# A change to a kernel

A Trainium2 kernel in raw Bass. Each change is traced through the code before it is run; then its result is given, and at the end why.

## The inputs

From the reference program:

~~~python
kernel_name = 'mk_gnn_resnorm_d2_gnn_r8_33d477'
~~~

The reference program's inputs, by name, type and shape:

~~~text
x: float32 [384, 1024]
src: int32 [6528]
dst: int32 [6528]
edge_type_5: int32 [6528]
edge_type_8: int32 [6528]
L0_gnn_edge_type_weights: float32 [4]
L0_gnn_wq: float32 [1024, 1024]
L0_gnn_bq: float32 [1024]
L0_gnn_wk: float32 [1024, 1024]
L0_gnn_bk: float32 [1024]
L0_gnn_wv: float32 [1024, 1024]
L0_gnn_bv: float32 [1024]
L0_gnn_wiq: float32 [1024, 1024]
L0_gnn_biq: float32 [1024]
L0_gnn_wik: float32 [1024, 1024]
L0_gnn_bik: float32 [1024]
L0_gnn_wiv: float32 [1024, 1024]
L0_gnn_biv: float32 [1024]
L0_gnn_wo: float32 [1024, 1024]
L0_gnn_bo: float32 [1024]
L1_gnn_weight: float32 [8, 1024, 1024]
L1_gnn_root: float32 [1024, 1024]
L1_gnn_bias: float32 [1024]
L1_gnn_w_gate: float32 [2048, 1024]
L1_gnn_b_gate: float32 [1024]
~~~

## The kernel

This version passes the check below. Parts that the changes do not touch are left out, as marked.

~~~python
import concourse.bass as bass
from concourse import mybir
from contextlib import ExitStack
F32 = mybir.dt.float32
F32R = mybir.dt.float32r
BF16 = mybir.dt.bfloat16
F16 = mybir.dt.float16
I32 = mybir.dt.int32
ALU = mybir.AluOpType
ACT = mybir.ActivationFunctionType
AX = mybir.AxisListType
P = 128
N = 384
NT = N // P
D = 1024
KT = D // P
H = 16
DH = D // H
E = 6528
EC = E // P
R = 8
EPS = 1e-5
HALF = 512
UNIT = KT * P
RING = 4
U_F1 = 0
U_F2 = 3 * KT
U_V2 = 5 * KT
U_WO = 6 * KT
U_ROOT = 7 * KT
U_REL = 8 * KT
U_GX = U_REL + R * KT
U_GU = U_GX + KT
UNITS = U_GU + KT
XC = 4
WARM_UP = 20
LATE = 26
EARLY_GROUPS = ((0, 5), (5, 10), (10, 15), (15, 20), (20, LATE))
LATE_GROUPS = ((26, 31), (31, 36), (36, 41), (41, 46), (46, EC))
COUNT_GROUPS = EARLY_GROUPS + LATE_GROUPS
FIND_FROM = 3
ALONE = 4
BEHIND_UNITS = 2
RELS = 16
LATER = 256.0
EXACT = 4096.0
PAIRS = NT * N
PLACES = R * PAIRS
ABSENT = -1e30
SCORE_SCALE = 1.0 / (DH ** 0.5)
PAIRED = H // 2 * NT
SLOTS = 8
SUMS = 16
TURN = 4
WEIGH = 5
TAKE = WEIGH + NT
WO_LAST = 3
SCORE_BEHIND = (6, 8, 10, 12, 17, 19)
NARROW = 4
EARLY = len(SCORE_BEHIND)
V_BANK = (0, 1, 4, 5, 6, 7)
def build(nc, x_nat, x_t, edges, keys_src, keys_dst, type_w, bias_f, bo, bias, b_gate, weights, out):
    ctx = ExitStack()
    with ctx:
        base = nc.sbuf_base
        base = (base + 31) // 32 * 32
        place = [base]
        def region(size):
            at = place[0]
            place[0] += (size + 31) // 32 * 32
            return at
        def sb(name, cols, dt, at=None, parts=P):
            size = cols * (2 if dt in (BF16, F16) else 4)
            if at is None:
                at = region(size)
            return nc.alloc_sbuf_tensor_at(name, [parts, cols], dt, offset=at)
        raw = sb("raw", RING * UNIT, F32)
        w_hi = sb("w_hi", RING * UNIT, F32R)
        w_lo = sb("w_lo", RING * UNIT, F32R)
        ACTS = KT * N
# ... lines 81 to 92 left out
        nothing = sb("nothing", PAIRS, F32, z1 + 2 * ACTS * 4)
# ... lines 94 to 107 left out
        gated = sb("gated", ACTS, F32, z1 + ACTS * 4)
        fixed = sb("fixed", ACTS, F32, z1 + 2 * ACTS * 4)
        KEY = ACTS // P
# ... lines 111 to 116 left out
        ut_hi = sb("ut_hi", ACTS, F32R, z2)
        ut_lo = sb("ut_lo", ACTS, F32R, z2 + ACTS * 4)
        result = sb("result", ACTS, F32, z2 + 2 * ACTS * 4)
# ... lines 120 to 122 left out
        xt_hi = sb("xt_hi", ACTS, F32R, z3)
        xt_lo = sb("xt_lo", ACTS, F32R, z3 + ACTS * 4)
# ... lines 125 to 141 left out
        C_PAIR, C_PLACE, C_KIND, C_KEY = (i * EC for i in range(4))
# ... lines 143 to 148 left out
        diag = sb("diag", NT, F32)
        mask_value = sb("mask_value", EC, F32)
        kind_value = sb("kind_value", EC, F32)
        most = sb("most", 2, F32)
        counted = sb("counted", 1, I32)
        junk = sb("junk", P, F32)
        bias_col = sb("bias_col", 6 * KT, F32)
        tw = sb("tw", 4, F32)
        tw2 = sb("tw2", 4, F32)
        tw3 = sb("tw3", 4, F32)
        sm = sb("sm", SLOTS + 2 * SUMS, F32)
        stats = sb("stats", NT * 12, F32)
        mv = sb("mv", NT * 2, F32)
        rstd = sb("rstd", NT, F32)
        nhalf = sb("nhalf", NT, F32)
        vare = sb("vare", NT, F32)
        negmean = sb("negmean", NT, F32)
        shift = sb("shift", NT, F32)
        assert place[0] <= nc.sbuf_usable_end, (place[0], nc.sbuf_usable_end)
        bank = [ctx.enter_context(nc.psum_tensor(f"bank{i}", [P, HALF], F32)) for i in range(8)]
        def sem(name):
            return ctx.enter_context(nc.semaphore(name))
        raw_loaded = [sem(f"raw_loaded{j}") for j in range(RING)]
        hi_split = sem("hi_split")
        lo_split = sem("lo_split")
        unit_done = sem("unit_done")
# ... lines 175 to 198 left out
        x_hi = sem("x_hi")
        x_ready = sem("x_ready")
# ... lines 201 to 227 left out
        var_made = sem("var_made")
# ... lines 229 to 243 left out
        x1h_ready = sem("x1h_ready")
        agg_done = sem("agg_done")
        mean_hi_made = sem("mean_hi_made")
        mean_ready = sem("mean_ready")
        u_summed = sem("u_summed")
        u_made = sem("u_made")
        u_turned = sem("u_turned")
        ut_hi_made = sem("ut_hi_made")
        ut_ready = sem("ut_ready")
        tanh_made = sem("tanh_made")
        z_summed = sem("z_summed")
        out_made = sem("out_made")
        stored = sem("stored")
        FIRST_LO = 2
        key_row = nc.dram_tensor("key_row", (1, E), F32, kind="Internal").ap()
        mask_memory = nc.dram_tensor("mask_table", (P * PAIRS + P, 1), F32, kind="Internal")
        mask_table = mask_memory.ap()
        mask_diag = bass.AP(mask_memory, 0, [[PAIRS + 1, P], [N + P, NT]])
        count_table = nc.dram_tensor("count_table", (P * PLACES + P, 1), F32, kind="Internal").ap()
        late_table = nc.dram_tensor("late_table", (P * PAIRS + P, 1), F32, kind="Internal").ap()
        late_image = late_table[0:P * PAIRS, :].rearrange("(p n) a -> p (n a)", p=P)
        mask_image = mask_table[0:P * PAIRS, :].rearrange("(p n) a -> p (n a)", p=P)
        count_image = count_table[0:P * PLACES, :].rearrange("(p n) a -> p (n a)", p=P)
        def pair_row(c):
            return pairs[c // KEY][:, c % KEY * P:(c % KEY + 1) * P]
        def key_at(c0, c1):
            at = 0 if c0 < KEY else KEY
            assert c1 <= KEY or c0 >= KEY
            return keys[0 if c0 < KEY else 1][:, (c0 - at) * P:(c1 - at) * P]
        def pairs_at(c0, c1):
            k = c0 // KEY
            assert (c1 - 1) // KEY == k
            return pairs[k][:, (c0 - k * KEY) * P:(c1 - k * KEY) * P]
        def key_row_of(c):
            return key_at(c, c + 1)
        CNT_BANKS = 2
        def turned(t, half):
            return bank[2 * t + half][:, :].rearrange("p (k n) -> p k n", k=KT // 2)
        def x1t_tile(x1t, t, half):
            return x1t[:, half * (ACTS // 2):(half + 1) * (ACTS // 2)]\
                .rearrange("p (k n) -> p k n", k=KT // 2)[:, :, t * P:(t + 1) * P]
        def score_bank(g, e):
            return bank[(2 if g < NARROW or g % 2 else 0) + e]
        def logit_slot(n):
            n %= SLOTS
            return logit_a[:, n * N:(n + 1) * N] if n < 2 * NT else logit_b[:, (n - 2 * NT) * N:(n - 2 * NT + 1) * N]
        def low_at(n):
            return sm[:, n % SLOTS:n % SLOTS + 1]
        def sum_at(n, wide=1):
            return sm[:, SLOTS + n % SUMS:SLOTS + n % SUMS + wide]
        def inverse_at(n, wide=1):
            return sm[:, SLOTS + SUMS + n % SUMS:SLOTS + SUMS + n % SUMS + wide]
        def pt_slot(pt, n):
            return pt[:, n % (2 * NT) * N:(n % (2 * NT) + 1) * N]
        def turned_tile(n):
            p, j = divmod(n, 2 * NT)
            return p, 1 - j // NT, j % NT
        def prob_tile(g, e):
            return prob[2 * (g // NT % 2) + e][:, g % NT * N:(g % NT + 1) * N]
        block = ctx.enter_context(nc.Block())
        @block.sync
        def _(sp):
            for c in range(XC):
                s = slice(c * ACTS // XC, (c + 1) * ACTS // XC)
                sp.dma_start(xt_raw[:, s], x_t[:, s]).then_inc(x_loaded[c], 16)
                if c == 0:
                    sp.dma_start(raw[:, 0:UNIT], weights[0]).then_inc(raw_loaded[0], 16)
            for j in range(1, RING):
                sp.dma_start(raw[:, j * UNIT:(j + 1) * UNIT], weights[j]).then_inc(raw_loaded[j], 16)
            def load(u, j):
                sp.wait_ge(lo_split, u - RING + 1)
                sp.dma_start(raw[:, j * UNIT:(j + 1) * UNIT],
                             weights[bass.ds(u, 1)].rearrange("a p n -> (a p) n")).then_inc(raw_loaded[j], 16)
            sp.wait_ge(const_made, 9)
            load(RING, 0)
            sp.dma_start(late_image, absent[:, :]).then_inc(late_cleared, 16)
            sp.dma_start(mask_image, absent[:, :]).then_inc(mask_cleared, 16)
            for r in range(R):
                if r % 3 == 0:
                    load(RING + 1 + r // 3, 1 + r // 3)
                sp.dma_start(count_image[:, r * PAIRS:(r + 1) * PAIRS], nothing[:, :]).then_inc(count_cleared, 16)
            with sp.Fori(2, U_WO // RING + 1) as i:
                for j in range(RING):
                    load(i * RING + j, j)
            sp.wait_ge(score_done, PAIRED)
            sp.dma_start(x1[:, :], x_nat).then_inc(xres_loaded, 16)
            sp.wait_ge(logit_made, H * NT)
            sp.dma_start(row_bias[:, :], bo.partition_broadcast(P)).then_inc(bo_loaded, 16)
            with sp.Fori(U_WO // RING + 1, U_ROOT // RING + 1) as i:
                for j in range(RING):
                    load(i * RING + j, j)
            sp.wait_ge(count_sent, 16 * EC)
            sp.dma_start(a_hi[:, :].bitcast(F32), count_image).then_inc(a_loaded, 16)
            with sp.Fori(U_ROOT // RING + 1, U_REL // RING) as i:
                for j in range(RING):
                    load(i * RING + j, j)
            sp.wait_ge(xb_made, 1)
            sp.dma_start(row_bias[:, :], bias.partition_broadcast(P)).then_inc(rb_loaded, 16)
            with sp.Fori(U_REL // RING, U_GU // RING) as i:
                for j in range(RING):
                    load(i * RING + j, j)
            sp.wait_ge(u_made, 2 * NT)
            sp.dma_start(row_bias[:, :], b_gate.partition_broadcast(P)).then_inc(bg_loaded, 16)
            with sp.Fori(U_GU // RING, UNITS // RING) as i:
                for j in range(RING):
                    load(i * RING + j, j)
            for n in range(2 * NT):
                sp.wait_ge(out_made, n + 1)
                sp.dma_start(out[n // 2][:, n % 2 * HALF:(n % 2 + 1) * HALF],
                             result[:, n * HALF:(n + 1) * HALF]).then_inc(stored, 16)
            sp.wait_ge(stored, 16 * 2 * NT)
        @block.gpsimd
        def _(pool):
            g = nc.gpsimd
            g.memset(ident[:, :], 0.0).then_inc(const_made, 1)
            g.memset(ones[:, :], 1.0).then_inc(const_made, 1)
            g.memset(nhalf[:, :], -0.5).then_inc(const_made, 1)
            g.iota(spare_i[:, 0:1], pattern=[[0, 1]], base=P * PAIRS, channel_multiplier=1).then_inc(const_made, 1)
            g.iota(spare_i[:, 1:2], pattern=[[0, 1]], base=P * PLACES, channel_multiplier=1).then_inc(const_made, 1)
            pool.wait_ge(const_made, 5)
# ... lines 364 to 369 left out
            def split_lo(u, j):
                pool.wait_ge(hi_split, u + 1)
                s = slice(j * UNIT, (j + 1) * UNIT)
                g.tensor_tensor(w_lo[:, s], raw[:, s], w_hi[:, s], ALU.subtract).then_inc(lo_split, 1)
            pool.wait_ge(rows_made, 1)
            pool.dma_start(key_row[0, :].rearrange("(c p) -> c p", p=P), erow_f[:, 3 * P:4 * P]).then_inc(rows_stored, 16)
            pool.wait_ge(rows_stored, 16)
            at = 0
            for row in keys:
                pool.dma_start(row[:, :], key_row[0, at:at + row.shape[1]].partition_broadcast(P)).then_inc(keys_loaded, 16)
                at += row.shape[1]
            pool.wait_ge(lo_split, FIRST_LO)
            for j in range(FIRST_LO, RING):
                split_lo(j, j)
            pool.wait_ge(mask_cleared, 16)
            pool.wait_ge(diag_made, 1)
            pool.dma_start(mask_diag, diag[:, :], allow_slow_non_contiguous=True).then_inc(diag_placed, 16)
            def group_start(groups, c):
                return [a for a, _ in groups].index(c) if c in [a for a, _ in groups] else None
            def send_mask(c):
                group = group_start(EARLY_GROUPS, c)
                if group is not None:
                    pool.wait_ge(mask_placed, group + 1)
                if c == 0:
                    pool.wait_ge(diag_placed, 16)
                else:
                    pool.wait_ge(mask_sent, 16 * c)
                g.indirect_dma_start(mask_table, bass.IndirectOffsetOnAxis(ap=place_at[:, c:c + 1], axis=0),
                                     mask_value[:, c:c + 1], None).then_inc(mask_sent, 16)
            def send_late(c):
                group = group_start(LATE_GROUPS, c)
                if group is not None:
                    pool.wait_ge(late_placed, group + 1)
                if c == LATE:
                    pool.wait_ge(late_cleared, 16)
                else:
                    pool.wait_ge(late_sent, 16 * (c - LATE))
                g.indirect_dma_start(late_table, bass.IndirectOffsetOnAxis(ap=place_at[:, c:c + 1], axis=0),
                                     mask_value[:, c:c + 1], None).then_inc(late_sent, 16)
            def send_count(c):
                group = group_start(COUNT_GROUPS, c)
                if group is not None:
                    pool.wait_ge(count_placed, group + 1)
                if c == 0:
                    pool.wait_ge(count_cleared, 16 * R)
                else:
                    pool.wait_ge(count_sent, 16 * c)
                g.indirect_dma_start(count_table, bass.IndirectOffsetOnAxis(ap=place_at[:, EC + c:EC + c + 1], axis=0),
                                     found[:, EC + c:EC + c + 1], None, compute_op=ALU.add).then_inc(count_sent, 16)
# ... lines 419 to 432 left out
            for g_ in range(PAIRED):
                pool.wait_ge(rsum, g_ + 1)
                for e in range(2):
                    g.tensor_scalar(prob_tile(g_, e), prob_tile(g_, e), inverse_at(2 * g_ + e), 1.0, ALU.mult,
                                    ALU.mult).then_inc(prob_ready, 1)
                if g_ < EARLY or g_ % 2:
                    send_count(counted_to)
                    counted_to += 1
            pool.wait_ge(lo_split, U_WO + RING)
            for j in range(RING):
                send_count(counted_to + j)
# ... lines 444 to 446 left out
            def inv_std(n):
                pool.wait_ge(var_made, n + 1)
                t = n % NT
                g.tensor_tensor(rstd[:, t:t + 1], vare[:, t:t + 1], nhalf[:, t:t + 1],
                                ALU.pow).then_inc(rstd_made, 1)
                pool.wait_ge(rstd_made, n + 1)
                g.tensor_tensor(shift[:, t:t + 1], negmean[:, t:t + 1], rstd[:, t:t + 1],
                                ALU.mult).then_inc(shift_made, 1)
            split_lo(U_ROOT, 0)
            inv_std(0)
            split_lo(U_ROOT + 1, 1)
            inv_std(1)
            pool.wait_ge(lo_split, U_ROOT + 3)
            split_lo(U_ROOT + 3, 3)
            inv_std(2)
            with pool.Fori(U_ROOT // RING + 1, UNITS // RING - 1) as i:
                for j in range(RING):
                    split_lo(i * RING + j, j)
            for j in range(RING - 1):
                split_lo(UNITS - RING + j, j)
            for t in range(NT):
                inv_std(NT + t)
        @block.scalar
        def _(act):
            a = nc.scalar
            def split_hi(u, j, i):
                act.wait_ge(raw_loaded[j], 16 * (i + 1))
                s = slice(j * UNIT, (j + 1) * UNIT)
                a.activation(w_hi[:, s], raw[:, s], ACT.Copy).then_inc(hi_split, 1)
            def split_unit(u):
                if u < UNITS:
                    if u >= RING:
                        act.wait_ge(unit_done, u - RING + 1)
                    split_hi(u, u % RING, u // RING)
            act.dma_start(erow_i[:, :], edges).then_inc(edges_loaded, 16)
            act.dma_start(tw[:, :], type_w.partition_broadcast(P)).then_inc(small_loaded, 16)
            act.dma_start(bias_col[:, :], bias_f).then_inc(small_loaded, 16)
            for c in range(XC):
                s = slice(c * ACTS // XC, (c + 1) * ACTS // XC)
                act.wait_ge(x_loaded[c], 16)
                a.activation(xt_hi[:, s], xt_raw[:, s], ACT.Copy).then_inc(x_hi, 1)
                if c == 0:
                    split_unit(0)
# ... lines 490 to 493 left out
            def split_next(first_round, j, lead=0):
                act.wait_ge(raw_loaded[j % RING], (first_round + (j - lead) // RING + 2) * 16)
                s = slice(j % RING * UNIT, (j % RING + 1) * UNIT)
                a.activation(w_hi[:, s], raw[:, s], ACT.Copy).then_inc(hi_split, 1)
            def take_tile(u, j):
                act.wait_ge(unit_done, u + 1)
                a.activation(t1_hi[:, bass.ds(u * N, N)], bank[j % RING][:, 0:N], ACT.Identity,
                             bias=bias_col[:, bass.ds(u, 1)]).then_inc(f_hi, 1)
            def take_pairs(n):
                c0, c1 = (EARLY_GROUPS, LATE_GROUPS)[n % 2][n // 2]
                for a0, a1 in ((c0, min(c1, 2 * KEY)), (max(c0, 2 * KEY), c1)):
                    if a0 < a1:
                        ins = split_pairs(a0, a1)
                ins.then_inc(pairs_made, 1)
            def split_pairs(c0, c1):
                if c0 < KEY < c1:
                    a.activation(pairs_at(c0, KEY), key_at(c0, KEY), ACT.Copy, scale=1.0 / RELS)
                    c0 = KEY
                return a.activation(pairs_at(c0, c1), key_at(c0, c1), ACT.Copy, scale=1.0 / RELS)
# ... lines 513 to 550 left out
            def take_v(t):
                act.wait_ge(*((v_summed, t + 1) if t < NT - 1 else (unit_done, U_WO)))
                for n in (2 * t, 2 * t + 1):
                    a.activation(v2_hi[:, n * HALF:(n + 1) * HALF], bank[V_BANK[n]][:, :], ACT.Copy).then_inc(v_hi, 1)
            def softmax(g):
                if g % NT == 0 and g >= 2 * NT:
                    act.wait_ge(p_turned, 2 * (g - NT))
                for e in range(2):
                    n = 2 * g + e
                    act.wait_ge(logit_made, n + 1)
                    a.activation(prob_tile(g, e), logit_slot(n), ACT.Exp, scale=-1.0, bias=low_at(n),
                                 accum_out=sum_at(n)).then_inc(exp_done, 1)
            def take_pt(u):
                for n in (2 * u, 2 * u + 1):
                    act.wait_ge(p_turned, n + 1)
                    if n >= 2 * NT:
                        act.wait_ge(pv_done, n - 2 * NT + 1)
                    a.activation(pt_slot(pt_hi, n), bank[4 + n % 3][:, 0:N], ACT.Copy).then_inc(pt_hi_made, 1)
            def take_o(p):
                act.wait_ge(pv_done, 2 * NT * (p + 1))
                a.activation(o_hi[:, p * N:(p + 1) * N], bank[7][:, 0:N], ACT.Identity,
                             bias=bias_col[:, 5 * KT + p:5 * KT + p + 1]).then_inc(o_hi_made, 1)
# ... lines 573 to 600 left out
            def apply_norm(n, s, src, done):
                act.wait_ge(shift_made, n + 1)
                t = n % NT
                a.activation(src[:, s], src[:, s], ACT.Identity, scale=rstd[:, t:t + 1],
                             bias=shift[:, t:t + 1]).then_inc(done, 1)
            def take_x1t(t):
                for half in range(2):
                    act.wait_ge(x1_turned, 2 * t + half + 1)
                    a.activation(x1t_tile(x1t_hi, t, half), turned(t, half), ACT.Copy).then_inc(x1t_hi_made, 1)
            def take_counts(n):
                act.wait_ge(cnt_summed, n + 1)
                r = n % R
                a.activation(rcount[:, r * N:(r + 1) * N], bank[6 + r % CNT_BANKS][:, 0:N],
                             ACT.Copy).then_inc(cnt_taken, 1)
# ... lines 615 to 638 left out
            def take_mean(n, k):
                act.wait_ge(mean_scaled, n + 1)
                act.wait_ge(unit_done, n + (U_REL - 1))
                b = k % 2
                a.activation(mean_hi[:, b * N:(b + 1) * N], bank[6 + b][:, 0:N],
                             ACT.Copy).then_inc(mean_hi_made, 1)
            with act.Fori(0, R) as r:
                for k in range(KT):
                    n = r * KT + k
                    take_mean(n, k)
                    act.wait_ge(unit_done, n + U_REL)
                    split_next(r * 2 + U_REL // RING, k + RING - 1, RING)
            act.wait_ge(unit_done, U_GX)
            split_unit(U_GX + RING - 1)
            for k in range(KT):
                act.wait_ge(u_turned, k + 1)
                a.activation(ut_hi[:, k * N:(k + 1) * N], bank[6 + k % 2][:, 0:N],
                             ACT.Copy).then_inc(ut_hi_made, 1)
                if k % 2:
                    split_unit(U_GX + RING + k // 2)
            for t in range(NT):
                s = slice(t * D, (t + 1) * D)
                a.activation(gated[:, s], u_nat[:, s], ACT.Tanh).then_inc(tanh_made, 1)
            for u in range(U_GX + 2 * RING, UNITS):
                split_unit(u)
            for n in range(2 * NT):
                apply_norm(NT + n // 2, slice(n * HALF, (n + 1) * HALF), result, out_made)
        @block.vector
        def _(v):
            d = nc.vector
            chained = [0]
            def after(ins):
                chained[0] += 1
                ins.then_inc(dve, 1)
                v.wait_ge(dve, chained[0])
            d.memset(zeros[:, :], 0.0).then_inc(warm_zeros, 1)
            d.memset(junk[:, :], 0.0).then_inc(f_lo, RING)
            d.memset(rstd[:, :], 0.0).then_inc(mean_ready, 1)
            d.memset(sm[:, :], 0.0).then_inc(same_found, 1)
            def first_lo(u):
                v.wait_ge(hi_split, u + 1)
                s = slice(u * UNIT, (u + 1) * UNIT)
                d.tensor_tensor(w_lo[:, s], raw[:, s], w_hi[:, s], ALU.subtract).then_inc(lo_split, 1)
            def next_lo(u):
                v.wait_ge(lo_split, u)
                v.wait_ge(hi_split, u + 1)
                s = slice(u % RING * UNIT, (u % RING + 1) * UNIT)
                d.tensor_tensor(w_lo[:, s], raw[:, s], w_hi[:, s], ALU.subtract).then_inc(lo_split, 1)
            v.wait_ge(edges_loaded, 16)
            src_row, dst_row, kind_row, rel_row = (erow_i[:, i * P:(i + 1) * P] for i in range(4))
# ... lines 689 to 691 left out
            after(d.scalar_tensor_tensor(pair_f, erow_h[:, :], float(N - P * PAIRS), erow_a[:, :], ALU.mult, ALU.add))
            d.scalar_tensor_tensor(key_f, pair_f, float(RELS), rel_row, ALU.mult, ALU.add).then_inc(rows_made, 1)
            after(d.scalar_tensor_tensor(erow_a[:, :], src_row, float(PLACES), dst_row, ALU.mult, ALU.add))
            after(d.scalar_tensor_tensor(erow_a[:, :], erow_h[:, :], float(N - P * PLACES), erow_a[:, :],
                                         ALU.mult, ALU.add))
            d.scalar_tensor_tensor(place_f, rel_row, float(PAIRS), erow_a[:, :],
                                   ALU.mult, ALU.add).then_inc(rows_made, 1)
            after(d.tensor_scalar(erow_k[:, 0:P], kind_row, 3, None, ALU.add))
            after(d.tensor_scalar(erow_k[:, P:2 * P], erow_k[:, 0:P], 3, None, ALU.bitwise_and))
            d.tensor_copy(kind_f, erow_k[:, P:2 * P]).then_inc(rows_made, 1)
            for c in range(XC):
                s = slice(c * ACTS // XC, (c + 1) * ACTS // XC)
                v.wait_ge(x_hi, c + 1)
                d.tensor_tensor(xt_lo[:, s], xt_raw[:, s], xt_hi[:, s], ALU.subtract).then_inc(x_ready, 1)
                if c == 0:
                    first_lo(0)
            for u in range(1, FIRST_LO):
                first_lo(u)
            v.wait_ge(small_loaded, 32)
            after(d.tensor_scalar(tw3[:, :], tw[:, :], -1.0, None, ALU.mult))
            d.tensor_tensor(tw2[:, :], tw[:, :], tw3[:, :], ALU.min).then_inc(tw_dve, 1)
            v.wait_ge(const_made, 9)
            after(d.tensor_scalar(same[:, :], later[:, :], LATER - 1.0, 1.0, ALU.mult, ALU.add))
            after(d.tensor_copy(spare[:, :], spare_i[:, :]))
            def softplus():
                v.wait_ge(tw_act, 1)
                d.tensor_scalar(tw2[:, :], tw2[:, :], 1.0, None, ALU.add).then_inc(tw_dve, 1)
                v.wait_ge(tw_act, 2)
                v.wait_ge(tw_dve, 2)
                after(d.tensor_scalar(tw3[:, :], tw[:, :], 0.0, None, ALU.max))
                after(d.tensor_tensor(tw3[:, :], tw3[:, :], tw2[:, :], ALU.add))
                after(d.tensor_scalar(tw[:, :], tw3[:, :], 1.0 / SCORE_SCALE, None, ALU.mult))
                d.tensor_scalar(diag[:, :], ones[:, 0:NT], tw[:, 3:4], None, ALU.mult).then_inc(diag_made, 1)
            def take_tile(u):
                v.wait_ge(f_hi, u + 1)
                if u < U_F2:
                    hi, lo = t1_hi[:, u * N:(u + 1) * N], t1_lo[:, u * N:(u + 1) * N]
                else:
                    hi, lo = (t2[:, (u - U_F2) * N:(u - U_F2 + 1) * N] for t2 in (t2_hi, t2_lo))
                d.scalar_tensor_tensor(lo, bank[u % RING][:, 0:N], bias_col[:, u:u + 1], hi,
                                       ALU.add, ALU.subtract).then_inc(f_lo, 1)
            def find_same(row, key, to, n):
                v.wait_ge(same_found, n + 1)
                d.scalar_tensor_tensor(junk[:, :], row, cols[:, key:key + 1], same[:, :], ALU.is_equal, ALU.mult,
                                       accum_out=found[:, to:to + 1]).then_inc(same_found, 1)
            def find_group(k, row, key, group, n, placed):
                c0, c1 = group
                for c in range(c0, c1):
                    find_same(row(c), key + c, k + c, n + c - c0)
                s = slice(k + c0, k + c1)
                v.wait_ge(same_found, 1 + n + c1 - c0)
                after(d.scalar_tensor_tensor(moved[:, s], found[:, s], LATER, to_spare[:, s], ALU.is_ge, ALU.mult))
                d.tensor_tensor(place_at[:, s], moved[:, s], cols[:, s], ALU.add).then_inc(placed, 1)
# ... lines 745 to 784 left out
            def take_v_lo(t):
                for n in (2 * t, 2 * t + 1):
                    s = slice(n * HALF, (n + 1) * HALF)
                    v.wait_ge(v_hi, n + 1)
                    d.tensor_tensor(v2_lo[:, s], bank[V_BANK[n]][:, :], v2_hi[:, s],
                                    ALU.subtract).then_inc(v_ready, 1)
            def logits(g):
                v.wait_ge(score_done, g + 1)
                for e in range(2):
                    n = 2 * g + e
                    if n >= SLOTS:
                        v.wait_ge(exp_done, n - SLOTS + 1)
                    t = g % NT
                    d.tensor_tensor_reduce(logit_slot(n), score_bank(g, e)[:, 0:N], mask[:, t * N:(t + 1) * N],
                                           -SCORE_SCALE, -ABSENT * 10, ALU.add, ALU.min,
                                           low_at(n)).then_inc(logit_made, 1)
            def sums(g):
                v.wait_ge(exp_done, 2 * g + 2)
                d.reciprocal(inverse_at(2 * g, 2), sum_at(2 * g, 2)).then_inc(rsum, 1)
            def take_pt_lo(u):
                for n in (2 * u, 2 * u + 1):
                    v.wait_ge(pt_hi_made, n + 1)
                    d.tensor_tensor(pt_slot(pt_lo, n), bank[4 + n % 3][:, 0:N], pt_slot(pt_hi, n),
                                    ALU.subtract).then_inc(pt_ready, 1)
            def take_o_lo(p):
                v.wait_ge(o_hi_made, p + 1)
                s = slice(p * N, (p + 1) * N)
                d.scalar_tensor_tensor(o_lo[:, s], bank[7][:, 0:N], bias_col[:, 5 * KT + p:5 * KT + p + 1],
                                       o_hi[:, s], ALU.add, ALU.subtract).then_inc(o_ready, 1)
# ... lines 814 to 851 left out
            def row_stats(t, half, src):
                after(d.bn_stats(stats[:, 12 * t + 6 * half:12 * t + 6 * half + 6],
                                 src[:, t * D + half * HALF:t * D + (half + 1) * HALF]))
            def norm_stats(t):
                after(d.bn_aggr(mv[:, 2 * t:2 * t + 2], stats[:, 12 * t:12 * t + 12]))
                after(d.tensor_scalar(negmean[:, t:t + 1], mv[:, 2 * t:2 * t + 1], -1.0, None, ALU.mult))
                d.tensor_scalar(vare[:, t:t + 1], mv[:, 2 * t + 1:2 * t + 2], EPS, None,
                                ALU.add).then_inc(var_made, 1)
            def take_x1t_lo(t):
                for half in range(2):
                    v.wait_ge(x1t_hi_made, 2 * t + half + 1)
                    d.tensor_tensor(x1t_tile(x1t_lo, t, half), turned(t, half), x1t_tile(x1t_hi, t, half),
                                    ALU.subtract).then_inc(x1t_ready, 1)
# ... lines 865 to 895 left out
            def invert_count(r):
                one = rcount[:, r * N:(r + 1) * N]
                d.tensor_scalar(one, one, 1.0, None, ALU.max).then_inc(rc_made, 1)
                v.wait_ge(rc_made, r * 2 + 1)
                d.reciprocal(one, one).then_inc(rc_made, 1)
            def take_means(r):
                v.wait_ge(rc_made, r * 2 + 2)
                for k in range(KT):
                    n = r * KT + (k + 1)
                    b = k % 2
                    v.wait_ge(agg_done, n)
                    d.tensor_tensor(bank[6 + b][:, 0:N], bank[6 + b][:, 0:N], rcount[:, r * N:(r + 1) * N],
                                    ALU.mult).then_inc(mean_scaled, 1)
                    v.wait_ge(mean_hi_made, n)
                    d.tensor_tensor(mean_lo[:, b * N:(b + 1) * N], bank[6 + b][:, 0:N],
                                    mean_hi[:, b * N:(b + 1) * N], ALU.subtract).then_inc(mean_ready, 1)
            invert_count(0)
            for r in range(R):
# ... lines 914 to 917 left out
            for n in range(2 * NT):
                if n // 2 < NT - 1:
                    v.wait_ge(u_summed, n // 2 + 1)
                else:
                    v.wait_ge(unit_done, U_GX)
                s = slice(n * HALF, (n + 1) * HALF)
                d.tensor_tensor(u_nat[:, s], bank[n][:, :], row_bias[:, (n % 2) * HALF:(n % 2 + 1) * HALF],
                                ALU.add).then_inc(u_made, 1)
            for k in range(KT):
                v.wait_ge(ut_hi_made, k + 1)
                s = slice(k * N, (k + 1) * N)
                d.tensor_tensor(ut_lo[:, s], bank[6 + k % 2][:, 0:N], ut_hi[:, s],
                                ALU.subtract).then_inc(ut_ready, 1)
            v.wait_ge(unit_done, U_GX)
            after(d.tensor_tensor(x1[:, :], x1h_hi[:, :], x1h_lo[:, :], ALU.add))
            v.wait_ge(bg_loaded, 16)
            for t in range(NT):
                s = slice(t * D, (t + 1) * D)
                v.wait_ge(tanh_made, t + 1)
                after(d.tensor_tensor(gated[:, s], gated[:, s], x1[:, s], ALU.subtract))
                after(d.tensor_tensor(fixed[:, s], gated[:, s], row_bias[:, :], ALU.mult))
                after(d.scalar_tensor_tensor(fixed[:, s], x1[:, s], 2.0, fixed[:, s], ALU.mult, ALU.add))
            v.wait_ge(hi_split, UNITS)
            v.wait_ge(lo_split, UNITS - 1)
            s = slice((RING - 1) * UNIT, RING * UNIT)
            d.tensor_tensor(w_lo[:, s], raw[:, s], w_hi[:, s], ALU.subtract).then_inc(lo_split, 1)
            for t in range(NT):
                for half in range(2):
                    s = slice(t * D + half * HALF, t * D + (half + 1) * HALF)
                    v.wait_ge(z_summed, 2 * t + half + 1)
                    after(d.tensor_tensor(result[:, s], bank[2 * t + half][:, :], gated[:, s], ALU.mult))
                    after(d.tensor_tensor(result[:, s], result[:, s], fixed[:, s], ALU.add))
                    row_stats(t, half, result)
                norm_stats(t)
        @block.tensor
        def _(pe):
            mm = nc.tensor.matmul
            def three(dst, l_hi, l_lo, r_hi, r_lo, start, stop):
                mm(dst, l_hi, r_hi, start=start, stop=False)
                mm(dst, l_hi, r_lo, start=False, stop=False)
                return mm(dst, l_lo, r_hi, start=False, stop=stop)
            def f_unit(u, j, src_hi, src_lo, at, piecewise=False):
                pe.wait_ge(lo_split, u + 1)
                for k in range(KT):
                    if piecewise and k % (KT // XC) == 0:
                        pe.wait_ge(x_ready, k // (KT // XC) + 1)
                    w = slice((j % RING) * UNIT + k * P, (j % RING) * UNIT + (k + 1) * P)
                    m = bass.ds(at + k * N, N)
                    last = three(bank[j % RING][:, 0:N], w_hi[:, w], w_lo[:, w], src_hi[:, m], src_lo[:, m],
                                 k == 0, k == KT - 1)
                last.then_inc(unit_done, 1)
            pe.wait_ge(warm_zeros, 1)
            with pe.Fori(0, WARM_UP // 4):
                for _ in range(4):
                    mm(bank[7][:, 0:N], zeros[:, 0:P], zeros[:, 0:N], start=True, stop=True)
            pe.wait_ge(f_lo, 1)
            f_unit(0, 0, xt_hi, xt_lo, 0, piecewise=True)
            pe.wait_ge(rows_made, 3)
            pe.wait_ge(const_made, 6)
            for n in range(4):
                nc.tensor.transpose(bank[7][:, n * EC:(n + 1) * EC], erow_f[:, n * P:(n + 1) * P],
                                    ident[0:EC, 0:EC]).then_inc(cols_turned, 1)
            for j in range(1, KT):
                pe.wait_ge(f_lo, j + 1)
                f_unit(j, j, xt_hi, xt_lo, 0)
            with pe.Fori(KT // RING, 3 * KT // RING) as i:
                for j in range(RING):
                    pe.wait_ge(f_lo, i * RING + (j + 1))
                    f_unit(i * RING + j, j, xt_hi, xt_lo, 0)
# ... lines 987 to 994 left out
            def scores(g):
# ... lines 996 to 1000 left out
                else:
                    pe.wait_ge(logit_made, 2 * g if g < NARROW else 2 * (g - 1))
                sq = slice(p * N + t * P, p * N + (t + 1) * P)
                sk = slice(ACTS + p * N, ACTS + (p + 1) * N)
# ... lines 1005 to 1022 left out
            def weigh_v(u):
                for n in (2 * u, 2 * u + 1):
                    p, e, m = turned_tile(n)
                    if n == 0:
                        pe.wait_ge(v_ready, 2 * NT)
                    if n % (2 * NT) == 0 and p >= 1:
                        pe.wait_ge(o_ready, p)
                    pe.wait_ge(pt_ready, n + 1)
                    sv = slice(m * D + p * P, m * D + p * P + (e + 1) * DH)
                    three(bank[7][0:(e + 1) * DH, 0:N], v2_hi[:, sv], v2_lo[:, sv], pt_slot(pt_hi, n), pt_slot(pt_lo, n),
                          m == 0, m == NT - 1).then_inc(pv_done, 1)
            def n_tile(w0, l_hi, l_lo, at, t, start, stop, banks=range(2 * NT)):
                s = slice(at + t * P, at + (t + 1) * P)
                for half in range(2):
                    w = slice(w0 + half * HALF, w0 + (half + 1) * HALF)
                    last = three(bank[banks[2 * t + half]][:, :], l_hi[:, s], l_lo[:, s], w_hi[:, w],
                                 w_lo[:, w], start, stop)
                return last
            def n_unit(u, l_hi, l_lo, k, start, stop, wait_tile=None, at=0):
                pe.wait_ge(lo_split, u + 1)
                for t in range(NT):
                    if wait_tile:
                        wait_tile(t)
                    last = n_tile(u % RING * UNIT, l_hi, l_lo, at + k * N, t, start, stop)
                last.then_inc(unit_done, 1)
            def v_tile(k, t):
                return n_tile(k % RING * UNIT, t1_hi, t1_lo, 2 * ACTS + k * N, t, k == 0, k == KT - 1, V_BANK)
            def scores_behind(tiles):
                if tiles in SCORE_BEHIND:
                    scores(SCORE_BEHIND.index(tiles))
# ... lines 1053 to 1093 left out
            def turn_x1(t):
                pe.wait_ge(x1_made, t + 1)
                for half in range(2):
                    for q in range(KT // 2):
                        k = half * (KT // 2) + q
                        last = nc.tensor.transpose(turned(t, half)[:, q, :], x1[:, t * D + k * P:t * D + (k + 1) * P],
                                                   ident[:, :])
                    last.then_inc(x1_turned, 1)
# ... lines 1102 to 1149 left out
            def sum_edges(k, at, with_lo):
                dst = bank[6 + k % 2][:, 0:N]
                for s_ in range(NT):
                    s = slice(s_ * D + k * P, s_ * D + (k + 1) * P)
                    m = slice(at + s_ * N, at + (s_ + 1) * N) if isinstance(at, int) else bass.ds(at + s_ * N, N)
                    mm(dst, x1h_hi[:, s], a_hi[:, m], start=s_ == 0, stop=False)
                    if with_lo:
                        mm(dst, x1h_hi[:, s], a_lo[:, m], start=False, stop=False)
                    last = mm(dst, x1h_lo[:, s], a_hi[:, m], start=False, stop=s_ == NT - 1)
                last.then_inc(agg_done, 1)
            def relations(with_lo):
                def aggregate(n, k, at):
                    pe.wait_ge(mean_ready, n)
                    sum_edges(k, at, with_lo)
                def weigh_mean(n, k):
                    pe.wait_ge(mean_ready, n + 2)
                    pe.wait_ge(lo_split, n + (U_REL + 1))
                    for t in range(NT):
                        last = n_tile(k % RING * UNIT, mean_hi, mean_lo, k % 2 * N, t, False, False)
                    last.then_inc(unit_done, 1)
# ... lines 1170 to 1182 left out
                for t in range(NT):
                    for k in range(KT - 2, KT):
                        if t == 0:
                            pe.wait_ge(mean_ready, n0 + k + 2)
                            pe.wait_ge(lo_split, n0 + k + U_REL + 1)
                        last = n_tile(k % RING * UNIT, mean_hi, mean_lo, k % 2 * N, t, False, k == KT - 1)
                        if t == NT - 1 and k < KT - 1:
                            last.then_inc(unit_done, 1)
                    last.then_inc(u_summed if t < NT - 1 else unit_done, 1)
            pe.wait_ge(x1h_ready, 1)
            pe.wait_ge(cnt_taken, R)
# ... lines 1194 to 1203 left out
            for k in range(KT):
                n_unit(U_GX + k, x1t_hi, x1t_lo, k, k == 0, False,
                       (lambda t: pe.wait_ge(u_made, 2 * t + 2)) if k == 0 else None)
                for kk in range(2 * k, min(2 * k + 2, KT)):
                    if kk >= 2:
                        pe.wait_ge(ut_ready, kk - 1)
                    for t in range(NT):
                        last = nc.tensor.transpose(
                            bank[6 + kk % 2][:, t * P:(t + 1) * P],
                            u_nat[:, t * D + kk * P:t * D + (kk + 1) * P], ident[:, :])
                    last.then_inc(u_turned, 1)
            pe.wait_ge(ut_ready, KT)
            for k in range(KT - RING):
                n_unit(U_GU + k, ut_hi, ut_lo, k, False, False)
            for n in range(2 * NT):
                t, half = divmod(n, 2)
                for k in range(KT - RING, KT):
                    if n == 0:
                        pe.wait_ge(lo_split, U_GU + k + 1)
                    l = slice(k * N + t * P, k * N + (t + 1) * P)
                    w = slice(k % RING * UNIT + half * HALF, k % RING * UNIT + (half + 1) * HALF)
                    last = three(bank[n][:, :], ut_hi[:, l], ut_lo[:, l], w_hi[:, w], w_lo[:, w],
                                 False, k == KT - 1)
                last.then_inc(z_summed, 1)
def kernel(**inputs):
    import numpy as np
    import concourse.bacc as bacc
    from concourse.bass_utils import run_bass_kernel_spmd as run
    i = {k: np.asarray(v) for k, v in inputs.items()}
    p, n, d = 128, 384, 1024
    kt, nt = d // p, n // p
    e = i["src"].shape[0]
    def f_order(w):
        return w.reshape(kt, p, kt, p).transpose(0, 3, 2, 1).reshape(kt, p, d)
    def n_order(w):
        return w.reshape(kt, p, d)
    g = {k[7:]: v for k, v in i.items() if k.startswith("L")}
    weights = np.concatenate(
        [f_order(g[k]) for k in ("wq", "wk", "wv", "wiq", "wik")]
        + [n_order(g["wiv"].T), n_order(g["wo"].T), n_order(g["root"])]
        + [n_order(w) for w in g["weight"]]
        + [n_order(g["w_gate"][d:]), n_order(g["w_gate"][:d])])
    arrays = {
        "x_nat": i["x"].reshape(nt, p, d).transpose(1, 0, 2).reshape(p, nt * d),
        "x_t": i["x"].T.reshape(kt, p, n).transpose(1, 0, 2).reshape(p, kt * n),
        "edges": np.concatenate([i[k].reshape(e // p, p) for k in ("src", "dst", "edge_type_5", "edge_type_8")], 1),
        "keys_src": i["src"], "keys_dst": i["dst"],
        "type_w": g["edge_type_weights"],
        "bias_f": np.concatenate([g[k].reshape(kt, p) for k in ("bq", "bk", "bv", "biq", "bik", "biv")]).T,
        "bo": g["bo"], "bias": g["bias"], "b_gate": g["b_gate"],
        "weights": weights,
    }
    arrays = {k: np.ascontiguousarray(v) for k, v in arrays.items()}
    nc = bacc.Bacc("TRN2", target_bir_lowering=False, num_devices=1)
    args = [nc.dram_tensor(k, v.shape, mybir.dt.from_np(v.dtype), kind="ExternalInput").ap()
            for k, v in arrays.items()]
    out = nc.dram_tensor("out_dram", (nt, p, d), mybir.dt.float32, kind="ExternalOutput").ap()
    build(nc, *args, out)
    r = run(nc, [arrays], core_ids=[0])
    return np.asarray(r.results[0]["out_dram"]).reshape(n, d)
~~~

## The check

Each version is built for the chip and then run in the instruction-level simulator with its race detector on. The run must end, and the outputs must be finite and agree with the reference within bounds. A version can fail by a data race, a semaphore race, a deadlock, NaN or inf, wrong values, a read of memory that it has not written, or a refusal by the build. The simulator fills memory that was never written with NaN and refuses most reads of bytes that still belong to an earlier tile.

## Change 1, to the kernel above

~~~diff
--- before.py
+++ after.py
@@ -33,7 +33,7 @@
 U_GU = U_GX + KT
 UNITS = U_GU + KT
 XC = 4
-WARM_UP = 20
+WARM_UP = 32
 LATE = 26
 EARLY_GROUPS = ((0, 5), (5, 10), (10, 15), (15, 20), (20, LATE))
 LATE_GROUPS = ((26, 31), (31, 36), (36, 41), (41, 46), (46, EC))
@@ -57,6 +57,7 @@
 WO_LAST = 3
 SCORE_BEHIND = (6, 8, 10, 12, 17, 19)
 NARROW = 4
+QUARTER = HALF // 2
 EARLY = len(SCORE_BEHIND)
 V_BANK = (0, 1, 4, 5, 6, 7)
 def build(nc, x_nat, x_t, edges, keys_src, keys_dst, type_w, bias_f, bo, bias, b_gate, weights, out):
@@ -158,6 +159,7 @@
         tw3 = sb("tw3", 4, F32)
         sm = sb("sm", SLOTS + 2 * SUMS, F32)
         stats = sb("stats", NT * 12, F32)
+        last_stats = sb("last_stats", 6 * D // QUARTER, F32)
         mv = sb("mv", NT * 2, F32)
         rstd = sb("rstd", NT, F32)
         nhalf = sb("nhalf", NT, F32)
@@ -253,6 +255,8 @@
         tanh_made = sem("tanh_made")
         z_summed = sem("z_summed")
         out_made = sem("out_made")
+        last_made = sem("last_made")
+        last_rstd = sem("last_rstd")
         stored = sem("stored")
         FIRST_LO = 2
         key_row = nc.dram_tensor("key_row", (1, E), F32, kind="Internal").ap()
@@ -348,7 +352,10 @@
                 for j in range(RING):
                     load(i * RING + j, j)
             for n in range(2 * NT):
-                sp.wait_ge(out_made, n + 1)
+                if n < 2 * NT - 2:
+                    sp.wait_ge(out_made, n + 1)
+                else:
+                    sp.wait_ge(last_made, n - 2 * NT + 3)
                 sp.dma_start(out[n // 2][:, n % 2 * HALF:(n % 2 + 1) * HALF],
                              result[:, n * HALF:(n + 1) * HALF]).then_inc(stored, 16)
             sp.wait_ge(stored, 16 * 2 * NT)
@@ -464,8 +471,10 @@
                     split_lo(i * RING + j, j)
             for j in range(RING - 1):
                 split_lo(UNITS - RING + j, j)
-            for t in range(NT):
+            for t in range(NT - 1):
                 inv_std(NT + t)
+            pool.wait_ge(var_made, 2 * NT)
+            g.tensor_tensor(rstd[:, NT - 1:NT], vare[:, NT - 1:NT], nhalf[:, NT - 1:NT], ALU.pow).then_inc(last_rstd, 1)
         @block.scalar
         def _(act):
             a = nc.scalar
@@ -661,7 +670,7 @@
                 a.activation(gated[:, s], u_nat[:, s], ACT.Tanh).then_inc(tanh_made, 1)
             for u in range(U_GX + 2 * RING, UNITS):
                 split_unit(u)
-            for n in range(2 * NT):
+            for n in range(2 * NT - 2):
                 apply_norm(NT + n // 2, slice(n * HALF, (n + 1) * HALF), result, out_made)
         @block.vector
         def _(v):
@@ -703,7 +712,7 @@
                 s = slice(c * ACTS // XC, (c + 1) * ACTS // XC)
                 v.wait_ge(x_hi, c + 1)
                 d.tensor_tensor(xt_lo[:, s], xt_raw[:, s], xt_hi[:, s], ALU.subtract).then_inc(x_ready, 1)
-                if c == 0:
+                if c == XC - 2:
                     first_lo(0)
             for u in range(1, FIRST_LO):
                 first_lo(u)
@@ -941,7 +950,11 @@
             v.wait_ge(lo_split, UNITS - 1)
             s = slice((RING - 1) * UNIT, RING * UNIT)
             d.tensor_tensor(w_lo[:, s], raw[:, s], w_hi[:, s], ALU.subtract).then_inc(lo_split, 1)
-            for t in range(NT):
+            v.wait_ge(unit_done, U_GU + KT - RING)
+            s = slice(NT * D - HALF, NT * D)
+            after(d.tensor_tensor(result[:, s], bank[2 * NT - 1][:, :], gated[:, s], ALU.mult))
+            after(d.tensor_tensor(fixed[:, s], result[:, s], fixed[:, s], ALU.add))
+            for t in range(NT - 1):
                 for half in range(2):
                     s = slice(t * D + half * HALF, t * D + (half + 1) * HALF)
                     v.wait_ge(z_summed, 2 * t + half + 1)
@@ -949,6 +962,22 @@
                     after(d.tensor_tensor(result[:, s], result[:, s], fixed[:, s], ALU.add))
                     row_stats(t, half, result)
                 norm_stats(t)
+            t = NT - 1
+            for q in range(D // QUARTER):
+                s = slice(t * D + q * QUARTER, t * D + (q + 1) * QUARTER)
+                c = q * QUARTER % HALF
+                v.wait_ge(z_summed, 2 * t + max(q, 1))
+                z = bank[2 * t][:, c:c + QUARTER] if q < 2 else bank[4 + q][:, 0:QUARTER]
+                after(d.tensor_tensor(result[:, s], z, gated[:, s], ALU.mult))
+                after(d.tensor_tensor(result[:, s], result[:, s], fixed[:, s], ALU.add))
+                after(d.bn_stats(last_stats[:, 6 * q:6 * q + 6], result[:, s]))
+            after(d.bn_aggr(mv[:, 2 * t:2 * t + 2], last_stats[:, :]))
+            d.tensor_scalar(vare[:, t:t + 1], mv[:, 2 * t + 1:2 * t + 2], EPS, None, ALU.add).then_inc(var_made, 1)
+            v.wait_ge(last_rstd, 1)
+            for half in range(2):
+                s = slice(t * D + half * HALF, t * D + (half + 1) * HALF)
+                d.tensor_scalar(result[:, s], result[:, s], mv[:, 2 * t:2 * t + 1], rstd[:, t:t + 1], ALU.subtract,
+                                ALU.mult).then_inc(last_made, 1)
         @block.tensor
         def _(pe):
             mm = nc.tensor.matmul
@@ -956,11 +985,9 @@
                 mm(dst, l_hi, r_hi, start=start, stop=False)
                 mm(dst, l_hi, r_lo, start=False, stop=False)
                 return mm(dst, l_lo, r_hi, start=False, stop=stop)
-            def f_unit(u, j, src_hi, src_lo, at, piecewise=False):
+            def f_unit(u, j, src_hi, src_lo, at):
                 pe.wait_ge(lo_split, u + 1)
                 for k in range(KT):
-                    if piecewise and k % (KT // XC) == 0:
-                        pe.wait_ge(x_ready, k // (KT // XC) + 1)
                     w = slice((j % RING) * UNIT + k * P, (j % RING) * UNIT + (k + 1) * P)
                     m = bass.ds(at + k * N, N)
                     last = three(bank[j % RING][:, 0:N], w_hi[:, w], w_lo[:, w], src_hi[:, m], src_lo[:, m],
@@ -971,7 +998,16 @@
                 for _ in range(4):
                     mm(bank[7][:, 0:N], zeros[:, 0:P], zeros[:, 0:N], start=True, stop=True)
             pe.wait_ge(f_lo, 1)
-            f_unit(0, 0, xt_hi, xt_lo, 0, piecewise=True)
+            pe.wait_ge(hi_split, 1)
+            for n, (w, x, arrived) in enumerate(((w_hi, xt_hi, x_hi), (w_hi, xt_lo, x_ready), (w_lo, xt_hi, x_ready))):
+                if n == 2:
+                    pe.wait_ge(lo_split, 1)
+                for k in range(KT):
+                    if k % (KT // XC) == 0 and n < 2:
+                        pe.wait_ge(arrived, k // (KT // XC) + 1)
+                    last = mm(bank[0][:, 0:N], w[:, k * P:(k + 1) * P], x[:, k * N:(k + 1) * N],
+                              start=n == 0 and k == 0, stop=n == 2 and k == KT - 1)
+            last.then_inc(unit_done, 1)
             pe.wait_ge(rows_made, 3)
             pe.wait_ge(const_made, 6)
             for n in range(4):
@@ -1214,17 +1250,28 @@
                     last.then_inc(u_turned, 1)
             pe.wait_ge(ut_ready, KT)
             for k in range(KT - RING):
-                n_unit(U_GU + k, ut_hi, ut_lo, k, False, False)
-            for n in range(2 * NT):
+                pe.wait_ge(lo_split, U_GU + k + 1)
+                for t in range(NT):
+                    for half in range(2):
+                        w = slice(k * UNIT + half * HALF, k * UNIT + (half + 1) * HALF)
+                        l = slice(k * N + t * P, k * N + (t + 1) * P)
+                        last = three(bank[2 * t + half][:, :], ut_hi[:, l], ut_lo[:, l], w_hi[:, w], w_lo[:, w], False,
+                                     k == KT - RING - 1 and t == NT - 1 and half == 1)
+                last.then_inc(unit_done, 1)
+            def z_part(n, c0, c1, to, first):
                 t, half = divmod(n, 2)
                 for k in range(KT - RING, KT):
                     if n == 0:
                         pe.wait_ge(lo_split, U_GU + k + 1)
                     l = slice(k * N + t * P, k * N + (t + 1) * P)
-                    w = slice(k % RING * UNIT + half * HALF, k % RING * UNIT + (half + 1) * HALF)
-                    last = three(bank[n][:, :], ut_hi[:, l], ut_lo[:, l], w_hi[:, w], w_lo[:, w],
-                                 False, k == KT - 1)
+                    w = slice(k % RING * UNIT + half * HALF + c0, k % RING * UNIT + half * HALF + c1)
+                    last = three(to, ut_hi[:, l], ut_lo[:, l], w_hi[:, w], w_lo[:, w],
+                                 first and k == KT - RING, k == KT - 1)
                 last.then_inc(z_summed, 1)
+            for n in range(2 * NT - 1):
+                z_part(n, 0, HALF, bank[n][:, :], False)
+            for q in range(2):
+                z_part(2 * NT - 1, q * QUARTER, (q + 1) * QUARTER, bank[6 + q][:, 0:QUARTER], True)
 def kernel(**inputs):
     import numpy as np
     import concourse.bacc as bacc
~~~

### Trace

**Step 1. The diff, in order.**
- `WARM_UP` goes from 20 to 32 and `QUARTER` = 256 is new.
- `last_stats`, 6·1024//256 = 24 fp32 columns, is new (96 bytes a partition).
- Semaphores `last_made` and `last_rstd` are new.
- sync: stores 4 and 5 wait on `last_made`.
- gpsimd: final `inv_std` runs for t = 0, 1; t = 2 gets a bare `pow` into `rstd[:, 2:3]`.
- scalar: final `apply_norm` covers n = 0..3.
- vector: `first_lo(0)` moves to after chunk 2; bank 5 is taken early into `result` and `fixed`; tile 2 is done in quarters from banks 4, 6 and 7; vector normalises it.
- tensor: unit 0 is written out in three passes, with waits on `hi_split`, `x_hi`, `x_ready`, `lo_split`; the `piecewise` argument goes.
- tensor: U_GU units 0..3 are written out, with a stop on bank 5; `z_part` fills banks 0..4, then banks 6 and 7.

**Step 2. Warm-up.** `pe.Fori(0, WARM_UP // 4)` makes 8 trips of 4 matmuls into bank 7, reading `zeros` behind `warm_zeros`. The count divides evenly. Unit 0 uses bank 0, and the transposes into bank 7 follow on the same in-order writer.

**Step 3. Unit 0 on PE.** Does each pass read finished data? Pass 0 reads `w_hi` slot 0 after `pe.wait_ge(hi_split, 1)`. ACT's first `hi_split` increment is `split_unit(0)`, issued after chunk 0. At k = 0, 2, 4, 6 it waits `x_hi` ≥ 1, 2, 3, 4. A chunk is 3072/4 = 768 columns, exactly two k of 384.
Pass 1 reads `xt_lo` behind `x_ready` 1..4. Pass 2 reads `w_lo` behind `lo_split` ≥ 1, and `xt_hi` was covered entirely in pass 0. Start is set only on the first of the 24 matmuls and stop on the last. The three products equal those of `three`. `last.then_inc(unit_done, 1)` keeps the count at 1.

**Step 4. The moved `first_lo(0)`.** Can it close a cycle? Vector does chunks 0, 1, 2 and then waits `hi_split` ≥ 1. ACT meets that after chunk 0, needing only `x_loaded[0]` and `raw_loaded[0]`. Vector waits for nothing from PE here, and chunk 3 comes next. PE waits `x_ready` 4 before `lo_split` 1; both arrive. gpsimd waits `lo_split` ≥ 2 before adding its own, so vector alone supplies 1 and 2. Sync's `load(RING, 0)` waits `lo_split` ≥ 1, which still follows the read of `raw` slot 0. ACT lines 490 to 493 are unseen.

**Step 5. Removed `piecewise` waits.** Inside `f_unit`, units 1..7 read all of `xt_hi` and `xt_lo` with only `lo_split`. PE has already passed `x_hi` ≥ 4 and `x_ready` ≥ 4 in unit 0, so those waits still stand ahead of them on the same queue.

**Step 6. U_GU units 0..3.** U_GU = 64 + 64 + 8 = 136, and 136 % 4 = 0, so unit U_GU+k sits in slot k, matching `slice(k * UNIT + ...)`. Each k waits `lo_split` ≥ 137+k and increments `unit_done` once, reaching 140. The stop flag is true only for k = 3, t = 2, half = 1, the final matmul on bank 5. Banks 0..4 stay open and continue in `z_part` with start False; GX's k = 0 set start.

**Step 7. Early bank 5 read.** Vector waits `unit_done` ≥ 136 + 8 − 4 = 140, which is unit k = 3's completion. Could PE write bank 5 afterwards? `for n in range(2 * NT - 1)` gives banks 0..4, then `bank[6 + q]`; bank 5 is not touched again, so there is neither a collision nor a write race.
Could the wait hang? Just before it vector forms the last `w_lo`, after `hi_split` ≥ 144. ACT's `split_unit(143)` itself waits `unit_done` ≥ 140, and PE reaches 140 needing only `lo_split` 140. gpsimd supplies 141..143 after `hi_split`. No cycle.

**Step 8. Bytes written earlier than before.** `result[:, 2560:3072]` is now written at `unit_done` 140 instead of after `z_summed`. Could an older user of those bytes remain? By then PE has finished GX and its transposes of `u_nat`, ACT's three Tanh reads are behind `tanh_made` 3, and vector's own work is in front. The remaining PE units read `ut_hi`, `ut_lo` (z2 and z2+ACTS·4) and the weight slots. `result` starts at z2+2·ACTS·4, outside both. The hidden alias lines cannot name a later reader among the printed PE code. `gated` and `fixed` for t = 2 came through `after`, so their values have landed.

**Step 9. Banks 6 and 7.** Their former contents are the turned `u_nat`. ACT reads them for `ut_hi` and vector for `ut_lo`; each `ut_ready` follows `ut_hi_made`, and `pe.wait_ge(ut_ready, KT)` precedes everything new. `z_part(5, ..., True)` sets start only at k = 4 and stop at k = 7, one group per bank. The PSUM page of the Trainium skill says a start clears the whole 2 KiB bank's bits on the written quadrants; each quarter having its own bank makes that harmless. The weight slices are HALF+0..256 and HALF+256..512, correct for half 1.

**Step 10. Tile 2 on vector.** `z_summed` reaches 5 after banks 0..4, then 6 and 7.
- q = 0, 1: waits 5 and 5, bank 4 columns 0..255 and 256..511.
- q = 2: waits 6, `bank[4+2]` = bank 6.
- q = 3: waits 7, bank 7.

PE may be writing bank 6 while vector reads bank 4, or bank 7 while it reads 6: different banks. For the right half, `fixed` already holds A·g + f, where A is GX plus k 0..3, and the quarter adds B·g. The total is (A+B)·g + f, as before. The left half uses untouched `fixed`. Each VectorE operation has at most one PSUM tensor input.

**Step 11. Statistics.** Four `bn_stats` of 256 elements fill columns 0..23 of `last_stats` before `bn_aggr` reads all 24. Groups are equal, so mean and variance are those of 1024 elements. Each is waited through `after`, which meets the skill's VectorE warning about same-engine reads after writes. `mv[:, 4:6]` holds mean and variance.

**Step 12. rstd handshake.** `var_made` counts 3 from the first norm, 4 and 5 for t = 0, 1, then 6. gpsimd runs `inv_std(3)`, `inv_std(4)`, waits 6 and writes `rstd[:, 2:3]`; vector waits `last_rstd` ≥ 1. Then (result − mean)·rstd uses two [P,1] fp32 scalars and matches scale and shift. No one needs `negmean` or `shift` for t = 2. ACT's last wait is `shift_made` ≥ 5, which `inv_std(4)` provides.

**Step 13. Stores.** n = 4 waits `last_made` ≥ 1 and n = 5 waits ≥ 2; vector increments in half order. n = 0..3 wait `out_made` 1..4, which ACT supplies. Six stores give 96 on `stored`. ACT touches none of tile 2's `result`.

**Step 14. Weighing.** No fault was found. The riskiest new access is the early bank 5 read and early write of `result`; `v.wait_ge(unit_done, U_GU + KT - RING)` closes it, together with `z_part` never targeting bank 5. The residue is in unseen aliases and the left-out ACT lines. The forecast is a pass.

Verdict before the run: it passes the check (chance of passing: 91 in 100).

### Result

The version passed the check. It also gave the right result on a Trainium2 chip.

## Why change 1 passed

A near version failed with a data race:

~~~text
PsumBankConflict: PSUM bank conflict (core 0): DVE READ(bank5) and the earlier PE WRITE(bank5) both use PSUM bank 5, partitions 0-31, and nothing orders them: the earlier instruction is PE instruction #3768 and engine DVE is only synchronized with PE instructions through #3756.
Prior Instruction I-6411 :  PE Matmult out=[dt.float32@bank5_set+256:[[512, 128], [1, 256]]] in=[dt.float32r@w_hi_50_set+3840:[[4096, 128], [1, 256]], dt.float32r@ut_lo_88_set+2944:[[3072, 128], [1, 128]]] start_tensor_calc=False stop_tensor_calc=True tile_size=(128, 128) tile_position=(0, 0)  update:S[z_summed]++1
[cut]
~~~

From that version to this one:

~~~diff
--- before.py
+++ after.py
@@ -951,4 +951,8 @@
             s = slice((RING - 1) * UNIT, RING * UNIT)
             d.tensor_tensor(w_lo[:, s], raw[:, s], w_hi[:, s], ALU.subtract).then_inc(lo_split, 1)
+            v.wait_ge(unit_done, U_GU + KT - RING)
+            s = slice(NT * D - HALF, NT * D)
+            after(d.tensor_tensor(result[:, s], bank[2 * NT - 1][:, :], gated[:, s], ALU.mult))
+            after(d.tensor_tensor(fixed[:, s], result[:, s], fixed[:, s], ALU.add))
             for t in range(NT - 1):
                 for half in range(2):
@@ -964,5 +968,6 @@
                 c = q * QUARTER % HALF
                 v.wait_ge(z_summed, 2 * t + max(q, 1))
-                after(d.tensor_tensor(result[:, s], bank[2 * t + q // 2][:, c:c + QUARTER], gated[:, s], ALU.mult))
+                z = bank[2 * t][:, c:c + QUARTER] if q < 2 else bank[4 + q][:, 0:QUARTER]
+                after(d.tensor_tensor(result[:, s], z, gated[:, s], ALU.mult))
                 after(d.tensor_tensor(result[:, s], result[:, s], fixed[:, s], ALU.add))
                 after(d.bn_stats(last_stats[:, 6 * q:6 * q + 6], result[:, s]))
@@ -1246,6 +1251,13 @@
             pe.wait_ge(ut_ready, KT)
             for k in range(KT - RING):
-                n_unit(U_GU + k, ut_hi, ut_lo, k, False, False)
-            def z_part(n, c0, c1):
+                pe.wait_ge(lo_split, U_GU + k + 1)
+                for t in range(NT):
+                    for half in range(2):
+                        w = slice(k * UNIT + half * HALF, k * UNIT + (half + 1) * HALF)
+                        l = slice(k * N + t * P, k * N + (t + 1) * P)
+                        last = three(bank[2 * t + half][:, :], ut_hi[:, l], ut_lo[:, l], w_hi[:, w], w_lo[:, w], False,
+                                     k == KT - RING - 1 and t == NT - 1 and half == 1)
+                last.then_inc(unit_done, 1)
+            def z_part(n, c0, c1, to, first):
                 t, half = divmod(n, 2)
                 for k in range(KT - RING, KT):
@@ -1254,11 +1266,11 @@
                     l = slice(k * N + t * P, k * N + (t + 1) * P)
                     w = slice(k % RING * UNIT + half * HALF + c0, k % RING * UNIT + half * HALF + c1)
-                    last = three(bank[n][:, c0:c1], ut_hi[:, l], ut_lo[:, l], w_hi[:, w], w_lo[:, w],
-                                 False, k == KT - 1 and c1 == HALF)
+                    last = three(to, ut_hi[:, l], ut_lo[:, l], w_hi[:, w], w_lo[:, w],
+                                 first and k == KT - RING, k == KT - 1)
                 last.then_inc(z_summed, 1)
             for n in range(2 * NT - 1):
-                z_part(n, 0, HALF)
-            z_part(2 * NT - 1, 0, QUARTER)
-            z_part(2 * NT - 1, QUARTER, HALF)
+                z_part(n, 0, HALF, bank[n][:, :], False)
+            for q in range(2):
+                z_part(2 * NT - 1, q * QUARTER, (q + 1) * QUARTER, bank[6 + q][:, 0:QUARTER], True)
 def kernel(**inputs):
     import numpy as np
~~~

The easiest place to break is the right half of tile 2. Vector works on one quarter while PE still sums the next.

The near version read `bank[2 * t + q // 2]`, which is bank 5 for both q = 2 and q = 3. At q = 2 vector waits for `z_summed` ≥ 6, which only the first quarter's last matmul supplies. PE then issues 4 · 3 = 12 more matmuls into bank 5's columns 256 to 511. The message shows this distance: DVE is synchronized through #3756, and the conflicting write is #3768 at `bank5_set+256`, carrying `z_summed`. The columns are disjoint, but the rule in the message and on the PSUM page goes by bank and partitions.

This version sends the quarters to `bank[6 + q][:, 0:QUARTER]`, so q = 2 reads bank 6 while PE fills bank 7.

The partial sum left in bank 5 is read once, behind `v.wait_ge(unit_done, U_GU + KT - RING)`, which is 140. PE does not write bank 5 again, because the loop is `range(2 * NT - 1)`. The partial product is folded into `fixed`, so (A+B)·g + f is kept. Each new bank holds one group, started by `first and k == KT - RING`. PE reaches it only after `pe.wait_ge(ut_ready, KT)`, when the old contents have been read.

The trace in hindsight. Steps 7, 9 and 10 decided it: bank 5 is read at `unit_done` 140 and never written later, and the quarters sit in banks 6 and 7. Recounted: waits 5, 5, 6, 7; 24 matmuls in unit 0; 24 columns of `last_stats`; 96 on `stored`. Step 4 left ACT lines unseen, step 8 left the buffer aliases unseen, and step 12 took the first norm's 3 on `var_made` from left-out lines. The pass settles those doubts for the simulator, and the separate chip run gave the right result. The trace did not state the alternative that failed, two quarters sharing bank 5, but step 10 tests exactly that overlap.

To carry over. When a PSUM result is split so that VectorE reads one part while TensorE writes the next, check that the parts lie in different banks or different 32-partition quadrants, since disjoint columns of one bank and quadrant still collide. If an earlier partial sum stays in another bank, check that it is read after its last matmul and added exactly once.
